# Degree sums on ScalarE: where the activations with an accumulator output put their elementwise result, and the layout of the scratch region they shared

A Trainium2 kernel in raw Bass, reviewed for correctness before it was run.

## The reference

~~~python
import numpy as np
import jax
import jax.numpy as jnp
def _softmax(x, axis=-1):
    return jax.nn.softmax(x, axis=axis)
def _gelu(x):
    return jax.nn.gelu(x, approximate=True)
def _silu(x):
    return jax.nn.silu(x)
def _sigmoid(x):
    return jax.nn.sigmoid(x)
def _layernorm(x, axis=-1, eps=1e-05):
    m = jnp.mean(x, axis=axis, keepdims=True)
    v = jnp.var(x, axis=axis, keepdims=True)
    return (x - m) / jnp.sqrt(v + eps)
def _scatter_add(tgt, idx, src, axis=0):
    return tgt.at[idx].add(src)
def _segment_sum(src, seg, n):
    return jax.ops.segment_sum(src, seg, n)
kernel_name = 'mk_gnn_preln_d2_gnn_r8_71c7cb'
def setup_inputs(seed: int=0):
    np.random.seed(seed)
    _w = jnp.asarray
    def _rec_inputs():
        import jax
        import jax.numpy as jnp
        _gk = jax.random.key(seed)
        x = -0.0002928 + 1 * jax.random.normal(jax.random.fold_in(_gk, 1), (1024, 512), jnp.float32)
        src = jax.random.randint(jax.random.fold_in(_gk, 2), (16384,), 0, 1024, jnp.int32)
        dst = jnp.minimum((1024 * jax.random.uniform(jax.random.fold_in(_gk, 3), (16384,)) ** 2.0).astype(jnp.int32), 8191)
        _o = jnp.argsort(dst, stable=True)
        src = src[_o]
        dst = dst[_o]
        return (x, src, dst)
    x, src, dst = _rec_inputs()
    def _L0_gnn_setup():
        import jax, jax.numpy as jnp
        import numpy as np
        NEG = -1000000.0
        key = jax.random.key(seed)
        ks = jax.random.split(key, 8)
        N, D_IN, D_Q, D_K, E = (1024, 512, 512, 512, 32768)
        s = 1.0 / np.sqrt(D_IN)
        return {'x': jax.random.normal(ks[0], (N, D_IN), dtype=jnp.float32), 'edge_index': jax.random.randint(ks[1], (2, E), 0, N, dtype=jnp.int64), 'Wq': jax.random.normal(ks[2], (D_IN, D_Q), dtype=jnp.float32) * s, 'bq': jax.random.normal(ks[3], (D_Q,), dtype=jnp.float32) * 0.01, 'Wk': jax.random.normal(ks[4], (D_IN, D_K), dtype=jnp.float32) * s, 'bk': jax.random.normal(ks[5], (D_K,), dtype=jnp.float32) * 0.01, 'Wv': jax.random.normal(ks[6], (D_IN, D_K), dtype=jnp.float32) * s, 'bv': jax.random.normal(ks[7], (D_K,), dtype=jnp.float32) * 0.01}
    _L0_gnn_all = _L0_gnn_setup()
    _L0_gnn_in = {k: v for k, v in _L0_gnn_all.items() if k in ('Wq', 'bq', 'Wk', 'bk', 'Wv', 'bv')}
    del _L0_gnn_all
    def _L1_gnn_setup():
        import jax, jax.numpy as jnp
        import numpy as np
        N = 1250
        E = 20000
        IN_C = 512
        HID = 512
        OUT_C = 512
        BN_EPS = 1e-05
        key = jax.random.key(seed)
        ks = jax.random.split(key, 8)
        x = jax.random.normal(ks[0], (N, IN_C), dtype=jnp.float32)
        src = jax.random.randint(ks[1], (E,), 0, N)
        off = jax.random.randint(ks[2], (E,), 1, N)
        dst = (src + off) % N
        edge_index = jnp.stack([src, dst]).astype(jnp.int64)
        W1 = jax.random.normal(ks[3], (IN_C, HID), dtype=jnp.float32) * (1.0 / np.sqrt(IN_C))
        b1 = jnp.zeros((HID,), dtype=jnp.float32)
        gamma = jnp.ones((HID,), dtype=jnp.float32)
        beta = jnp.zeros((HID,), dtype=jnp.float32)
        W2 = jax.random.normal(ks[4], (HID, OUT_C), dtype=jnp.float32) * (1.0 / np.sqrt(HID))
        b2 = jnp.zeros((OUT_C,), dtype=jnp.float32)
        return {'x': x, 'W1': W1, 'b1': b1, 'gamma': gamma, 'beta': beta, 'W2': W2, 'b2': b2, 'edge_index': edge_index}
    _L1_gnn_all = _L1_gnn_setup()
    _L1_gnn_in = {k: v for k, v in _L1_gnn_all.items() if k in ('W1', 'b1', 'gamma', 'beta', 'W2', 'b2')}
    del _L1_gnn_all
    return {'x': x, 'src': src, 'dst': dst, 'L0_gnn_Wq': _L0_gnn_in['Wq'], 'L0_gnn_bq': _L0_gnn_in['bq'], 'L0_gnn_Wk': _L0_gnn_in['Wk'], 'L0_gnn_bk': _L0_gnn_in['bk'], 'L0_gnn_Wv': _L0_gnn_in['Wv'], 'L0_gnn_bv': _L0_gnn_in['bv'], 'L1_gnn_W1': _L1_gnn_in['W1'], 'L1_gnn_b1': _L1_gnn_in['b1'], 'L1_gnn_gamma': _L1_gnn_in['gamma'], 'L1_gnn_beta': _L1_gnn_in['beta'], 'L1_gnn_W2': _L1_gnn_in['W2'], 'L1_gnn_b2': _L1_gnn_in['b2']}
def reference(x, src, dst, L0_gnn_Wq, L0_gnn_bq, L0_gnn_Wk, L0_gnn_bk, L0_gnn_Wv, L0_gnn_bv, L1_gnn_W1, L1_gnn_b1, L1_gnn_gamma, L1_gnn_beta, L1_gnn_W2, L1_gnn_b2):
    import jax
    import jax.numpy as jnp
    def _L0_gnn_ref(x, edge_index, Wq, bq, Wk, bk, Wv, bv):
        import jax, jax.numpy as jnp
        import numpy as np
        NEG = -1000000.0
        q = x @ Wq + bq
        k = x @ Wk + bk
        v = x @ Wv + bv
        N = x.shape[0]
        adj = jnp.zeros((N, N), dtype=x.dtype).at[edge_index[0], edge_index[1]].set(1.0)
        a = q @ k.T / jnp.sqrt(jnp.asarray(q.shape[-1], dtype=x.dtype))
        a = a * adj + (1.0 - adj) * NEG
        attn = jax.nn.softmax(a, axis=-1)
        return attn @ v
    def _L1_gnn_ref(x, W1, b1, gamma, beta, W2, b2, edge_index):
        import jax, jax.numpy as jnp
        import numpy as np
        N = 1250
        E = 20000
        IN_C = 512
        HID = 512
        OUT_C = 512
        BN_EPS = 1e-05
        n = x.shape[0]
        loops = jnp.arange(n, dtype=edge_index.dtype)
        src = jnp.concatenate([edge_index[0], loops])
        dst = jnp.concatenate([edge_index[1], loops])
        deg = jax.ops.segment_sum(jnp.ones_like(dst, dtype=x.dtype), dst, num_segments=n)
        dinv = jnp.where(deg > 0, deg ** (-0.5), 0.0)
        w = dinv[src] * dinv[dst]
        def agg(h):
            return jax.ops.segment_sum(w[:, None] * h[dst], src, num_segments=n)
        h = x @ W1 + b1
        h = agg(h)
        mu = jnp.mean(h, axis=0)
        var = jnp.var(h, axis=0)
        h = gamma * (h - mu) * jax.lax.rsqrt(var + BN_EPS) + beta
        h = jax.nn.relu(h)
        h = h @ W2 + b2
        h = agg(h)
        return h
    edge_index = jnp.stack([src, dst])
    h = jnp.maximum(_layernorm(x, axis=-1), 0.0)
    x = x + _L0_gnn_ref(h, edge_index, L0_gnn_Wq, L0_gnn_bq, L0_gnn_Wk, L0_gnn_bk, L0_gnn_Wv, L0_gnn_bv)
    h = jnp.maximum(_layernorm(x, axis=-1), 0.0)
    x = x + _L1_gnn_ref(h, L1_gnn_W1, L1_gnn_b1, L1_gnn_gamma, L1_gnn_beta, L1_gnn_W2, L1_gnn_b2, edge_index)
    return x
_drawn_inputs = setup_inputs
def setup_inputs(seed=0):
    import zlib
    import numpy as np
    out = dict(_drawn_inputs(seed))
    spreads = {'L1_gnn_b1': (0.0, 0.1),
     'L1_gnn_gamma': (1.0, 0.2),
     'L1_gnn_beta': (0.0, 0.1),
     'L1_gnn_b2': (0.0, 0.1)}
    factors = {'L0_gnn_bq': 64.0, 'L0_gnn_bk': 64.0, 'L0_gnn_bv': 6.618}
    for name, (base, spread) in spreads.items():
        noise = np.random.default_rng([zlib.crc32(name.encode()), seed]).standard_normal(out[name].shape)
        drawn = base * np.exp(spread * noise) if base else spread * noise
        out[name] = jnp.asarray(drawn.astype(out[name].dtype))
    for name, factor in factors.items():
        out[name] = (out[name] * factor).astype(out[name].dtype)
    return out
~~~

## The kernel before

This version failed with a data race:

~~~text
RaceCondition: Single-core race (core 0)
WRITE(unused) without proper synchronization with prior op WRITE(unused) which is Activation instruction #96, but this WRITE is only synchronized with Activation instructions through #91.
Prior Instruction I-562 : ACT Activation wait:S[turned]>=128 out=[dt.float16@unused_set:[[1024, 128], [1, 1024]], dt.float32@degp_set:[[8, 128], [1, 1]]] in=[dt.int16@cntD_set:[[8192, 128], [1, 1024]], 0, 1, 0] func=ActivationFunctionType.Copy  update:S[deg_sums]++1
Current Instruction I-563 : ACT Activation out=[dt.float16@unused_set:[[1024, 128], [1, 1024]], dt.float32@degp_set+1:[[8, 128], [1, 1]]] in=[dt.int16@cntD_set+1024:[[8192, 128], [1, 1024]], 0, 1, 0] func=ActivationFunctionType.Copy  update:S[deg_sums]++1
~~~

Parts that the change does not touch are left out, as marked.

~~~python
from contextlib import ExitStack
import concourse.bass as bass
from concourse import mybir
P = 128
N = 1024
D = 512
E = 16384
NT = N // P
KC = D // P
NCH = E // P
HALF = 512
WIN = 32
NWIN = N // WIN
PAIR = 2
NW = NWIN // PAIR
BLK = 8
KEYS = BLK * WIN
UNROLL = 3
PAD = 4
ROUNDS = NWIN * (2 + NCH // UNROLL)
RING = 8
ORDER = (14, 15) + tuple(range(14))
ITEM_BANKS = 6
LOADS = 2
XT = 4
P_UNIT = 32768.0
H_UNIT = 2048.0
EXACT = 4096.0
SCALE = float(D) ** -0.5
NEG = -1.0e6
EPS = 1e-5
ALU = mybir.AluOpType
ACT = mybir.ActivationFunctionType
AX = mybir.AxisListType
F32 = mybir.dt.float32
F32R = mybir.dt.float32r
BF16 = mybir.dt.bfloat16
F16 = mybir.dt.float16
I32 = mybir.dt.int32
I16 = mybir.dt.int16
def gnn_kernel(nc, x, src, dst, Wq, bq, Wk, bk, Wv, bv, W1, b1, gamma, beta, W2, b2, out):
    ctx = ExitStack()
    def sb(name, shape, dt, where=ctx):
        return where.enter_context(nc.sbuf_tensor(name, shape, dt))
    def shared(*groups):
        made = []
        for g in groups:
            s = ExitStack()
            made += [sb(name, shape, dt, s) for name, shape, dt in g]
            s.close()
        return made
    def hold(name, kib):
        sb(name, [P, 256 * kib], F32)
    hT, cnt = shared([("hT", [P, 2, KC, N], F32R)], [("cnt", [P, NT, N], F32R)])
    hold("region_hT", 32)
    M, x1 = shared([("M", [P, 2, KC, D], F32R)], [("x1", [P, NT, D], F32)])
    hold("region_M", 16)
    wB, wB_raw = shared([("wB", [P, 2, KC, D], F32R)], [("wB_raw", [P, 2, KC, D], F32)])
    hold("region_wB", 16)
    qh, qk_raw, key_oh = shared(
        [("qh", [P, NT, 2, KC * P], F32R)],
        [("qk_raw", [P, 2, KC, D], F32), ("key_oh", [P, RING, UNROLL, KEYS], BF16)])
    hold("region_qh", 32)
    WT, pT, h16, h16T, w_row, unused, cntD, _, hrow, g32 = shared(
        [("WT", [P, 2, 2, KC, D], F32R)],
        [("pT", [P, 2, NT, P], F32R), ("h16", [P, 2, D], F16), ("h16T", [P, 2, KC, P], F16), ("w_row", [P, D], F32),
         ("unused", [P, N], F16), ("cntD", [P, NT, NT, P], I16)],
        [("pT_place", [P, 2, 2, NT, P], F32R), ("hrow", [P, KC, D], F32)],
        [("g32", [P, KC, N], F32)])
    hold("region_WT", 32)
    v, zT, edge_i, edge_f, dst_low, src_low, steps, chunk1, hit, reach = shared(
        [("v", [P, NT, 2, D], F32R)], [("zT", [P, 2, KC, N], F32R)],
        [("edge_i", [P, 2, P], I32), ("edge_f", [P, 2, P], F32), ("dst_low", [P, P], I32), ("src_low", [P, P], I32), ("steps", [P, 2, P], F32), ("chunk1", [P, 2, NCH], F32),
         ("hit", [P, 2, NCH], F32), ("reach", [P, 2, NCH], F32)])
    hold("region_v", 32)
    T = sb("T", [P, 2, N], F32)
    cntT = sb("cntT", [P, NT, N], I16)
    xt = sb("xt", [P, XT, D], F32)
    ht, iota = shared([("ht", [P, D], F32)], [("iota", [P, KEYS], F16)])
    hold("region_ht", 2)
    vb, iota_s, scol = shared([("vb", [P, 2, D], F32)],
                              [("iota_s", [P, P, UNROLL], F16), ("scol", [P, NCH + PAD], F16)])
    hold("region_vb", 4)
    p16T, p16, src_oh = shared([("p16T", [P, 2, NT, P], F16), ("p16", [P, 2, N], F16)],
                               [("src_oh", [P, RING, P, UNROLL], BF16)])
    hold("region_p16T", 8)
    kcol = sb("kcol", [P, NCH + PAD], F32)
    hnT, res, res_h = shared(
        [("hnT", [P, 2, KC * P], F32R)],
        [("res", [P, HALF], F32R), ("res_h", [P, 2, P], F32R)])
    hold("region_hnT", 4)
    bias_row = sb("bias_row", [P, 2, D], F32)
    ident = sb("ident", [P, P], F32)
    identb = sb("identb", [P, P], BF16)
    zerob = sb("zerob", [P, P], BF16)
    half_pow = sb("half_pow", [P, NT], F32)
    bcol = sb("bcol", [P, 2, KC], F32)
    uw = sb("uw", [P, 2, KC], F32)
    bqbk = sb("bqbk", [P, 1], F32)
    hw = sb("hw", [P, 2, NT], F32)
    fill = sb("fill", [P, NT], F32)
    win0 = sb("win0", [P, 2], F32)
    ext = sb("ext", [P, 2], F32)
    lim = sb("lim", [P, 5], F32)
    lohi = sb("lohi", [1, NWIN], I32)
    xsum = sb("xsum", [P, 2, NT], F32)
    lnc = sb("lnc", [P, 4, NT], F32)
    degp = sb("degp", [P, NT], F32)
    deg = sb("deg", [P, NT], F32)
    dinv = sb("dinv", [P, NT], F32)
    degm = sb("degm", [P, 3], F32)
    flag = sb("flag", [1, 1], I32)
    smx = sb("smx", [P, 4, NT], F32)
    bnst = sb("bnst", [P, 2, 6], F32)
    bnag = sb("bnag", [P, NT, 2], F32)
    lnb = sb("lnb", [P, 3, NT], F32)
    bnc = sb("bnc", [P, 4, KC], F32)
    ps = ctx.enter_context(nc.psum_tensor("ps", [P, 8, HALF], F32))
    bank = lambda b: ps[:, b, :]
    sem_names = """
    ident_zeroed ident_ready zeros_ready pad_ready iota_ready tables_ready consts
    dst_in src_in ext_ready ext_ps edge_f_ready ecol_ps ecol_ready lim_ready lim_ps bounds_ready
    x_in0 x_in1 x_in2 x_in3 qk_bias_in bcol_in bias_in b1_in
    Wk_in0 Wk_in1 Wq_in0 Wq_in1 wB_in0 wB_in1 w_hi w_lo
    x_sums x_means x_squares ln_coef h_ready item_ps item_hi item_lo uw_ready fill_ready
    onehots onehots_used c_done c16 turned loops_added deg_sums
    deg_ready degm_ready degm_ps flag_ready dinv_ready
    s_ps mask_set masked top_ready exp_done rinv_ready p16_hi p16_lo p16_hi_in p16_lo_in p_hi p_lo pv_ps xb_ready x1_ready
    bn_ready ln2_coef h2_ready h16_hi h16_lo h16_hi_in h16_lo_in h2T_hi h2T_lo w1_ps h1_tmp h1_hi h1_lo
    cnt_act cnt_dve bc_ps bc_ready agg1_ps g_ready g_stats z_coef z_ready z_hi z_lo
    w2_ps h2b_tmp h2b_hi h2b_lo agg2_ps out_ready out_done0 out_done1 out_done2 out_done3
    res_ready res_used pool_step dve_step
    """.split()
    S = {n: ctx.enter_context(nc.semaphore(n)) for n in sem_names}
    K, Q = 0, 1
    start = {("t", K, 0): 4, ("t", K, 1): 5, ("t", K, 2): 6, ("t", K, 3): 7, ("t", Q, 0): 2, ("t", Q, 1): 3,
             ("t", Q, 2): 4, ("t", Q, 3): 5, ("m", 0, 0): 6, ("m", 1, 0): 7, ("m", 2, 0): 2, ("m", 3, 0): 3,
             ("h", 0, 0): 4, ("h", 1, 0): 5, ("h", 2, 0): 6, ("h", 3, 0): 7}
    ahead = [[], [], [("v", 0, 0), ("v", 1, 0)], [("v", 2, 0), ("h", 4, 0)], [("v", 3, 0), ("h", 5, 0)],
             [("h", 6, 0), ("h", 7, 0)], [("v", 4, 0)], [("v", 5, 0)], [("v", 6, 0)], [("v", 7, 0)], [("q", 0, 0)],
             [("q", 0, 1)], [("q", 0, 2), ("w", 0, 0)], [("q", 0, 3)], [], []]
    final = {("q", 1, c): 4 + c for c in range(KC)}
    items = list(start) + sum(ahead, []) + list(final)
    nth = lambda item: items.index(item) + 1
    item_bank = lambda item: start.get(item, final.get(item, 2 + (items.index(item) - len(start)) % ITEM_BANKS))
    last_in = lambda b, end: max([n for n, other in enumerate(items[:end], 1) if item_bank(other) == b] + [0])
    row_of = lambda t: T[:, t // 2, t % 2 * D:(t % 2 + 1) * D] if t < KC else hrow[:, t - KC, :]
    def item_dest(item, part):
        what, n, c = item
        if what == "h":
            return hT[:, part, :, n * P:(n + 1) * P]
        if what == "t":
            return WT[:, n, part, :, c * P:(c + 1) * P]
        if what == "m":
            return M[:, part, n, :]
        if what == "w":
            return w_row[:, :]
        if what == "q":
            return qh[:, 4 * n:4 * n + 4, part, c * P:(c + 1) * P]
        return v[:, n, part, :]
    def item_ps(item):
        ps_ = bank(item_bank(item))
        if item[0] in "ht":
            return ps_.rearrange("p (k n) -> p k n", k=KC)
        return ps_.rearrange("p (t n) -> p t n", t=4) if item[0] == "q" else ps_
    weights = [(Wv, wB, wB_raw, "wB_in", 16), (W1, wB, wB_raw, "wB_in", 32), (W2, wB, wB_raw, "wB_in", 48)]
    w_hi_count = lambda i, j: i * LOADS + j + 1
    def weight_load(i, j, what):
        k = KC // LOADS
        w, raw = weights[i][1:3]
        at, part = {"hi": (w, 0), "lo": (w, 1), "raw": (raw, 1)}[what]
        return at[:, part, j * k:(j + 1) * k, :]
    half_of_qk = lambda n, j: qk_raw[:, n, j * KC // LOADS:(j + 1) * KC // LOADS, :]
    half_in_dram = lambda w, j: w.rearrange("(k p) n -> p k n", p=P)[:, j * KC // LOADS:(j + 1) * KC // LOADS, :]
    ACT_COUNTS, DVE_COUNTS = (0, 1, 2, 3), (4, 5, 6, 7)
    block = ctx.enter_context(nc.Block())
    @block.sync
    def _(sp):
        sp.dma_start(edge_i[:, 0, :], dst.rearrange("(c j) -> c j", j=P)).then_inc(S["dst_in"], 16)
        sp.dma_start(edge_i[:, 1, :], src.rearrange("(c j) -> c j", j=P)).then_inc(S["src_in"], 16)
        def load_x(n):
            if XT <= n < NT + XT:
                sp.wait_ge(S["h_ready"], n - XT + 1)
            if n >= NT + XT:
                sp.wait_ge(S["x1_ready"], n - NT - XT + 1)
            sp.dma_start(xt[:, n % XT, :], x[(n % NT) * P:(n % NT + 1) * P, :]).then_inc(S[f"x_in{n % XT}"], 16)
        def turn_counts(t):
            if t == 0:
                sp.wait_ge(S["c16"], NW)
                sp.wait_ge(S["fill_ready"], 1)
            sp.dma_start_transpose(cntD[:, :, t, :], cntT[:, t, :]).then_inc(S["turned"], 16)
        def load_w(i):
            k = KC // LOADS
            for j in range(LOADS):
                sp.dma_start(weight_load(i, j, "raw"), weights[i][0].rearrange("(k p) n -> p k n", p=P)[
                    :, j * k:(j + 1) * k, :]).then_inc(S[f"{weights[i][3]}{j}"], 16)
        for j in range(LOADS):
            sp.dma_start(half_of_qk(Q, j), half_in_dram(Wq, j)).then_inc(S[f"Wq_in{j}"], 16)
        for t in range(XT):
            load_x(t)
        load_w(0)
        for t in range(XT, NT):
            load_x(t)
        for i, b in ((K, bq), (Q, bk)):
            sp.dma_start(bias_row[:, i, :], b.rearrange("(o n) -> o n", o=1).to_broadcast([P, D])).then_inc(S["qk_bias_in"], 16)
        for i, b in enumerate((gamma, beta)):
            sp.dma_start(bcol[:, i, :], b.rearrange("(c p) -> p c", p=P),
                         allow_slow_non_contiguous=True).then_inc(S["bcol_in"], 16)
        for t in range(XT):
            load_x(NT + t)
        sp.wait_ge(S["item_ps"], nth(("v", NT - 1, 0)))
        load_w(1)
        sp.wait_ge(S["uw_ready"], 4)
        sp.dma_start(bias_row[:, 0, :], bv.rearrange("(o n) -> o n", o=1).to_broadcast([P, D])).then_inc(S["bias_in"], 16)
        sp.dma_start(bias_row[:, 1, :], b1.rearrange("(o n) -> o n", o=1).to_broadcast([P, D])).then_inc(S["b1_in"], 16)
        def turn_p(t, part, split, done, landed):
            sp.wait_ge(S[split], t + 1)
# ... lines 218 to 220 left out
        def turn_h2(t, part, split, done, landed):
            sp.wait_ge(S[split], t + 1)
            if t >= 1:
                sp.wait_ge(S[done], t)
            sp.dma_start_transpose(h16T[:, part, :, :], h16[:, part, :]).then_inc(S[landed], 16)
        for t in range(KC):
            turn_counts(t)
# ... lines 228 to 278 left out
            pool.wait_ge(S["x_squares"], t + 2)
            step(pool.tensor_scalar(lnc[:, 1, p], xsum[:, 1, p], 1.0 / D, EPS, ALU.mult, ALU.add))
            step(pw(lnc[:, 2, p], lnc[:, 1, p], 2))
            pool.tensor_tensor(lnc[:, 3, p], lnc[:, 0, p], lnc[:, 2, p], ALU.mult).then_inc(S["ln_coef"], 2)
        for t in range(0, NT, 2):
            ln1(t)
        pool.wait_ge(S["deg_ready"], 1)
        pw(dinv[:, :], deg[:, :], NT).then_inc(S["dinv_ready"], 1)
        def add_bv(t):
            n = NT + t
            if t == 0:
                pool.wait_ge(S["bias_in"], 16)
            pool.wait_ge(S[f"x_in{n % XT}"], 16 * (n // XT + 1))
            pool.tensor_tensor(xt[:, n % XT, :], xt[:, n % XT, :], bias_row[:, 0, :], ALU.add).then_inc(S["xb_ready"], 1)
        def ln2_coef(t):
            pool.wait_ge(S["bn_ready"], t + 1)
            step(pool.tensor_scalar(lnb[:, 0, t:t + 1], bnag[:, t, 1:2], 1.0, EPS, ALU.mult, ALU.add))
            step(pw(lnb[:, 1, t:t + 1], lnb[:, 0, t:t + 1], 1))
            pool.tensor_scalar(lnb[:, 2, t:t + 1], bnag[:, t, 0:1], lnb[:, 1, t:t + 1], -1.0, ALU.mult,
                               ALU.mult).then_inc(S["ln2_coef"], 1)
        for t in range(XT):
            add_bv(t)
        for t in range(NT):
            ln2_coef(t)
            if t + XT < NT:
                add_bv(t + XT)
        for c in range(KC):
            pool.wait_ge(S["g_stats"], c + 1)
            step(pool.tensor_scalar(bnc[:, 0, c:c + 1], bnag[:, c, 1:2], 1.0, EPS, ALU.mult, ALU.add))
            step(pw(bnc[:, 1, c:c + 1], bnc[:, 0, c:c + 1], 1))
            if c == 0:
                pool.wait_ge(S["bcol_in"], 32)
            step(pool.tensor_tensor(bnc[:, 2, c:c + 1], bnc[:, 1, c:c + 1], bcol[:, 0, c:c + 1], ALU.mult))
            step(pool.tensor_tensor(bnc[:, 0, c:c + 1], bnag[:, c, 0:1], bnc[:, 2, c:c + 1], ALU.mult))
            pool.tensor_tensor(bnc[:, 3, c:c + 1], bcol[:, 1, c:c + 1], bnc[:, 0, c:c + 1],
                               ALU.subtract).then_inc(S["z_coef"], 1)
    @block.scalar
    def _(act):
        for j in range(LOADS):
            act.dma_start(half_of_qk(K, j), half_in_dram(Wk, j)).then_inc(S[f"Wk_in{j}"], 16)
        def split_w(i, loads=range(LOADS)):
            for j in loads:
                act.wait_ge(S[f"{weights[i][3]}{j}"], weights[i][4])
                act.activation(weight_load(i, j, "hi"), weight_load(i, j, "raw"),
                               ACT.Copy).then_inc(S["w_hi"], 1)
        def stats(t):
            if t == KC:
                act.wait_ge(S["item_ps"], nth(("m", KC - 1, 0)))
            for u in (t, t + 1):
                act.wait_ge(S[f"x_in{u % XT}"], 16 * (u // XT + 1))
                act.activation(row_of(u), xt[:, u % XT, :], ACT.Copy, accum_out=xsum[:, 0, u:u + 1]).then_inc(S["x_sums"], 1)
            act.wait_ge(S["x_sums"], t + 2)
            act.activation(lnc[:, 0, t:t + 2], xsum[:, 0, t:t + 2], ACT.Copy, scale=-1.0 / D).then_inc(S["x_means"], 2)
            act.wait_ge(S["x_means"], t + 2)
            for u in (t, t + 1):
                act.activation(row_of(u), xt[:, u % XT, :], ACT.Square, bias=lnc[:, 0, u:u + 1],
                               accum_out=xsum[:, 1, u:u + 1]).then_inc(S["x_squares"], 1)
        def layer_norm(t):
            act.wait_ge(S["ln_coef"], t + 1)
            act.activation(row_of(t), xt[:, t % XT, :], ACT.Relu,
                           bias=lnc[:, 3, t:t + 1], scale=lnc[:, 2, t:t + 1]).then_inc(S["h_ready"], 1)
        def counts(i):
            targets = slice(PAIR * WIN * ORDER[i], PAIR * WIN * (ORDER[i] + 1))
            act.wait_ge(S["c_done"], i + 1)
            act.activation(cntT[:, :, targets].rearrange("p b (w t) -> p w b t", w=PAIR),
                           ps[:, i % 2, :].rearrange("p (w b t) -> p w b t", w=PAIR, b=BLK), ACT.Copy).then_inc(S["c16"], 1)
        def hi_of(item):
            what, n, c = item
            act.wait_ge(S["item_ps"], nth(item))
            if what == "q":
                if item == ("q", 0, 0):
                    act.wait_ge(S["uw_ready"], 4)
                if item == ("q", 1, 0):
                    act.wait_ge(S["c_done"], NW)
                act.activation(item_dest(item, 0), item_ps(item), ACT.Identity,
                               bias=uw[:, 0, c:c + 1]).then_inc(S["item_hi"], 1)
            else:
                act.activation(item_dest(item, 0), item_ps(item), ACT.Copy).then_inc(S["item_hi"], 1)
        def mask_fill(t):
            if t == 0:
                act.wait_ge(S["fill_ready"], 1)
            if t >= 2:
                act.wait_ge(S["p16_lo"], t - 1)
            act.activation(T[:, t % 2, :], zerob[:, 0:1].to_broadcast([P, N]), ACT.Identity,
                           bias=fill[:, t:t + 1]).then_inc(S["mask_set"], 1)
        for item in list(start)[:8]:
            hi_of(item)
        stats(0)
        hi_of(("m", 0, 0))
        split_w(0, (0,))
        stats(2)
        hi_of(("m", 1, 0))
        split_w(0, (1,))
        for t in range(KC):
            layer_norm(t)
        for item in list(start)[10:]:
            hi_of(item)
        for i in range(NW):
            for item in ahead[i]:
                hi_of(item)
            if i == 2:
                for t in range(KC, NT):
                    layer_norm(t)
            counts(i)
            if i == 1:
                stats(4)
                stats(6)
        hi_of(("q", 1, 0))
        mask_fill(0)
        mask_fill(1)
        def softmax_exp(t):
            act.wait_ge(S["top_ready"], t + 1)
            act.activation(T[:, t % 2, :], T[:, t % 2, :], ACT.Exp, bias=smx[:, 1, t:t + 1], scale=SCALE,
                           accum_out=smx[:, 2, t:t + 1]).then_inc(S["exp_done"], 1)
        def p16_hi(t):
            act.wait_ge(S["exp_done"], t + 1)
            if t >= 1:
                act.wait_ge(S["p16_hi_in"], 16 * t)
            act.activation(p16[:, 0, :], T[:, t % 2, :], ACT.Copy, scale=P_UNIT).then_inc(S["p16_hi"], 1)
        def p_hi(t):
            act.wait_ge(S["p16_hi_in"], 16 * (t + 1))
            if t >= 1:
                act.wait_ge(S["pv_ps"], t)
            act.activation(pT[:, 0, :, :], p16T[:, 0, :, :], ACT.Copy, scale=1.0 / P_UNIT).then_inc(S["p_hi"], 1)
        def h2_relu(t):
            act.wait_ge(S["ln2_coef"], t + 1)
            if t >= 1:
                act.wait_ge(S["h16_lo"], t)
            act.activation(ht[:, :], x1[:, t, :], ACT.Relu, bias=lnb[:, 2, t:t + 1],
                           scale=lnb[:, 1, t:t + 1]).then_inc(S["h2_ready"], 1)
        def h2T_hi(t):
            act.wait_ge(S["h16_hi_in"], 16 * (t + 1))
            if t >= 1:
                act.wait_ge(S["w1_ps"], t)
            act.activation(hnT[:, 0, :], h16T[:, 0, :, :].rearrange("p k n -> p (k n)"), ACT.Copy,
                           scale=1.0 / H_UNIT).then_inc(S["h2T_hi"], 1)
        def h16_hi(t):
            act.wait_ge(S["h2_ready"], t + 1)
            if t >= 1:
                act.wait_ge(S["h16_hi_in"], 16 * t)
            act.activation(h16[:, 0, :], ht[:, :], ACT.Copy, scale=H_UNIT).then_inc(S["h16_hi"], 1)
        def h1_hi(t):
            act.wait_ge(S["h1_tmp"], t + 1)
            act.activation(qh[:, t, 0, :], vb[:, t % 2, :], ACT.Copy, scale=dinv[:, t:t + 1]).then_inc(S["h1_hi"], 1)
        def count_parts(blocks):
            for b in blocks:
                act.activation(cnt[:, b, :].rearrange("p (s n) -> p s n", n=P), cntD[:, b, :, :], ACT.Copy).then_inc(S["cnt_act"], 1)
        def degrees(blocks):
            act.wait_ge(S["turned"], 16 * NT)
            for b in blocks:
                act.activation(unused[:, :], cntD[:, b, :, :].rearrange("p t n -> p (t n)"), ACT.Copy,
                               accum_out=degp[:, b:b + 1]).then_inc(S["deg_sums"], 1)
        for i in range(NT + 3):
            if i >= NT:
                h1_hi(i - 3)
            if i == NT:
                count_parts(ACT_COUNTS[3:])
            if 1 <= i < NT - 1:
                mask_fill(i + 1)
            if 2 <= i <= NT:
                p_hi(i - 1)
            if 2 <= i <= NT + 1:
                h2_relu(i - 2)
                h16_hi(i - 2)
            if 2 <= i <= NT + 1:
                h2T_hi(i - 2)
            if i < NT:
                softmax_exp(i)
            if i == 1:
                p_hi(0)
            if i == 3:
                act.wait_ge(S["dinv_ready"], 1)
            if 3 <= i < NT:
                h1_hi(i - 3)
            if i < NT:
                p16_hi(i)
            if i == 0:
                hi_of(("q", 1, 1))
                split_w(1)
            if i == 1:
                hi_of(("q", 1, 2))
                hi_of(("q", 1, 3))
                degrees(range(KC))
            if i == 2:
                degrees(range(KC, NT))
            if i == NT + 1:
                act.wait_ge(S["bc_ps"], 1)
                act.activation(T[:, 1, :], ps[:, 4:6, :].rearrange("p a n -> p (a n)"),
                               ACT.Copy).then_inc(S["bc_ready"], 1)
            if i == NT - 1:
                act.wait_ge(S["s_ps"], NT)
                act.wait_ge(S["loops_added"], NT)
                count_parts(ACT_COUNTS[:3])
        split_w(2)
        for c in range(KC):
            act.wait_ge(S["z_coef"], c + 1)
            act.activation(g32[:, c, :], g32[:, c, :], ACT.Relu, bias=bnc[:, 3, c:c + 1],
                           scale=bnc[:, 2, c:c + 1]).then_inc(S["z_ready"], 1)
            act.wait_ge(S["z_ready"], c + 1)
            act.activation(zT[:, 0, c, :], g32[:, c, :], ACT.Copy).then_inc(S["z_hi"], 1)
        for t in range(NT):
            act.wait_ge(S["h2b_tmp"], t + 1)
            act.activation(qh[:, t, 0, :], vb[:, t % 2, :], ACT.Copy, scale=dinv[:, t:t + 1]).then_inc(S["h2b_hi"], 1)
    @block.vector
    def _(dve):
        n_steps = [0]
        def step(ins):
            n_steps[0] += 1
            ins.then_inc(S["dve_step"], 1)
            dve.wait_ge(S["dve_step"], n_steps[0])
        dve.memset(scol[:, NCH:], -1.0)
        dve.memset(kcol[:, NCH:], -1.0).then_inc(S["pad_ready"], 1)
        dve.wait_ge(S["dst_in"], 16)
        dve.tensor_reduce(ext[:, 0:1], edge_i[:, 0, :], AX.X, ALU.min)
        dve.tensor_reduce(ext[:, 1:2], edge_i[:, 0, :], AX.X, ALU.max).then_inc(S["ext_ready"], 1)
        step(dve.tensor_scalar(dst_low[:, :], edge_i[:, 0, :], WIN - 1, None, ALU.bitwise_and))
        step(dve.scalar_tensor_tensor(out=steps[:, 0, :], in0=dst_low[:, :], scalar=1.0 / BLK - 1.0, in1=edge_i[:, 0, :],
                                      op0=ALU.mult, op1=ALU.add))
        dve.wait_ge(S["src_in"], 16)
        step(dve.tensor_scalar(src_low[:, :], edge_i[:, 1, :], P - 1, None, ALU.bitwise_and))
        step(dve.scalar_tensor_tensor(out=steps[:, 1, :], in0=src_low[:, :], scalar=-1.0, in1=edge_i[:, 1, :],
                                      op0=ALU.mult, op1=ALU.add))
        dve.scalar_tensor_tensor(out=edge_f[:, 0, :], in0=steps[:, 1, :], scalar=float(WIN) / (P * BLK), in1=steps[:, 0, :],
                                 op0=ALU.mult, op1=ALU.add)
        dve.tensor_copy(edge_f[:, 1, :], src_low[:, :]).then_inc(S["edge_f_ready"], 1)
        dve.wait_ge(S["tables_ready"], 1)
        dve.wait_ge(S["ext_ps"], 1)
        low, high = (bank(1)[:, a * P:(a + 1) * P] for a in range(2))
        step(dve.tensor_scalar(hit[:, 0, :], low, win0[:, 1:2], None, ALU.is_le))
        step(dve.scalar_tensor_tensor(out=hit[:, 1, :], in0=high, scalar=win0[:, 0:1], in1=hit[:, 0, :], op0=ALU.is_ge,
                                      op1=ALU.mult))
        step(dve.tensor_tensor(reach[:, :, :], hit[:, 1:2, :].to_broadcast([P, 2, NCH]), chunk1[:, :, :], ALU.mult))
        step(dve.tensor_reduce(lim[:, 0:2], reach[:, :, :], AX.X, ALU.max))
        step(dve.tensor_scalar(lim[:, 2:3], lim[:, 1:2], 1.0, -1.0, ALU.max, ALU.mult))
        step(dve.scalar_tensor_tensor(out=lim[:, 3:4], in0=lim[:, 2:3], scalar=float(NCH + 1), in1=lim[:, 0:1], op0=ALU.add,
                                      op1=ALU.max))
        dve.scalar_tensor_tensor(out=lim[:, 4:5], in0=lim[:, 3:4], scalar=256.0, in1=lim[:, 2:3], op0=ALU.mult,
                                 op1=ALU.add).then_inc(S["lim_ready"], 1)
        def add_loops(b):
            dve.tensor_tensor(cntD[:, b, b, :], cntD[:, b, b, :], identb[:, :],
                              ALU.add).then_inc(S["loops_added"], 1)
        def split_w(i, j):
            dve.wait_ge(S["w_hi"], w_hi_count(i, j))
            dve.tensor_tensor(weight_load(i, j, "lo"), weight_load(i, j, "raw"),
                              weight_load(i, j, "hi").bitcast(F32), ALU.subtract).then_inc(S["w_lo"], 1)
        def lo_of(item):
            what, n, c = item
            dve.wait_ge(S["item_hi"], nth(item))
            hi = item_dest(item, 0).bitcast(F32)
            if what == "w":
                times_w_row((0, 1)).then_inc(S["item_lo"], 1)
            elif what == "q":
                dve.scalar_tensor_tensor(out=item_dest(item, 1), in0=item_ps(item),
                                         scalar=uw[:, 0, c:c + 1], in1=hi, op0=ALU.add,
                                         op1=ALU.subtract).then_inc(S["item_lo"], 1)
            else:
                dve.tensor_tensor(item_dest(item, 1), item_ps(item), hi, ALU.subtract).then_inc(S["item_lo"], 1)
        made = dve.alloc_register("made")
        dve.reg_mov(made, 0)
        dve.wait_ge(S["pad_ready"], 1)
        dve.wait_ge(S["iota_ready"], 1)
        dve.wait_ge(S["consts"], 1)
        def bounds_of(i):
            return [dve.value_load(lohi[0:1, win:win + 1], min_val=256, max_val=257 * NCH)
                    for win in (PAIR * ORDER[i], PAIR * ORDER[i] + 1)]
        def onehots(i, bounds):
            for a in range(PAIR):
                win = PAIR * ORDER[i] + a
                with dve.Fori(bounds[a] & (NCH - 1), bounds[a] >> 8, UNROLL) as c:
                    k = dve.snap(made, min_val=0, max_val=ROUNDS)
                    slot = k & (RING - 1)
                    dve.wait_ge(S["onehots_used"], k + 1)
                    for j in range(UNROLL):
                        dve.tensor_scalar(key_oh[:, bass.ds(slot, 1), j, :].rearrange("p a n -> p (a n)"), iota[:, :],
                                          kcol[:, bass.ds(c + j, 1)], -float(KEYS * win), ALU.subtract, ALU.is_equal)
                    dve.tensor_tensor(src_oh[:, bass.ds(slot, 1), :, :].rearrange("p a n u -> p (a n) u"), iota_s[:, :, :],
                                      scol[:, bass.ds(c, UNROLL)].rearrange("p (o u) -> p o u", o=1).to_broadcast(
                                          [P, P, UNROLL]), ALU.is_equal).then_inc(S["onehots"], 1)
                    dve.reg_add(made, made, 1)
        def columns_of_biases(n, ks):
            if (n, ks) == (K, (0, 1)):
                dve.wait_ge(S["qk_bias_in"], 32)
            for k in ks:
                ins = dve.scalar_tensor_tensor(out=qk_raw[:, n, k, :], in0=qk_raw[:, n, k, :], scalar=1.0,
                                               in1=bias_row[:, n, :], op0=ALU.mult, op1=ALU.mult,
                                               accum_out=uw[:, n, k:k + 1])
            if (n, ks) == (Q, (2, 3)):
                ins = dve.scalar_tensor_tensor(out=bias_row[:, 0, :], in0=bias_row[:, 0, :], scalar=1.0,
                                               in1=bias_row[:, 1, :], op0=ALU.mult, op1=ALU.mult, accum_out=bqbk[:, 0:1])
            ins.then_inc(S["uw_ready"], 1)
        def times_w_row(blocks):
            for t in blocks:
                ins = dve.scalar_tensor_tensor(out=row_of(t), in0=row_of(t), scalar=1.0, in1=w_row[:, :], op0=ALU.mult,
                                               op1=ALU.mult, accum_out=hw[:, 0, t:t + 1])
            return ins
        def mask_level():
            step(dve.tensor_scalar(hw[:, 1, :], hw[:, 0, :], bqbk[:, 0:1], -1.0, ALU.add, ALU.mult))
            dve.tensor_scalar(fill[:, :], hw[:, 1, :], NEG / SCALE, None, ALU.add).then_inc(S["fill_ready"], 1)
        early = list(start)
        for item in early[:2]:
            lo_of(item)
# ... lines 580 to 643 left out
        def p_lo(t):
            dve.wait_ge(S["p16_lo_in"], 16 * (t + 1))
            if t >= 1:
                dve.wait_ge(S["pv_ps"], t)
            dve.tensor_scalar(pT[:, 1, :, :], p16T[:, 1, :, :], 1.0 / P_UNIT, None, ALU.mult).then_inc(S["p_lo"], 1)
        def residual(t):
            n = NT + t
# ... lines 651 to 659 left out
        def h2T_lo(t):
            dve.wait_ge(S["h16_lo_in"], 16 * (t + 1))
            if t >= 1:
                dve.wait_ge(S["w1_ps"], t)
            dve.tensor_scalar(hnT[:, 1, :], h16T[:, 1, :, :].rearrange("p k n -> p (k n)"), 1.0 / H_UNIT, None,
                              ALU.mult).then_inc(S["h2T_lo"], 1)
        def h16_lo(t):
            dve.wait_ge(S["h16_hi"], t + 1)
            if t >= 1:
                dve.wait_ge(S["h16_lo_in"], 16 * t)
            dve.scalar_tensor_tensor(out=h16[:, 1, :], in0=ht[:, :], scalar=H_UNIT, in1=h16[:, 0, :], op0=ALU.mult,
                                     op1=ALU.subtract).then_inc(S["h16_lo"], 1)
        def h1_tmp(t):
# ... lines 673 to 679 left out
        def count_parts(blocks):
            for b in blocks:
                dve.tensor_copy(cnt[:, b, :].rearrange("p (s n) -> p s n", n=P), cntD[:, b, :, :]).then_inc(S["cnt_dve"], 1)
        dve.wait_ge(S["b1_in"], 16)
        for i in range(NT + 3):
# ... lines 685 to 729 left out
        def z_lo(c):
            dve.wait_ge(S["z_hi"], c + 1)
            dve.tensor_tensor(zT[:, 1, c, :], g32[:, c, :], zT[:, 0, c, :].bitcast(F32),
                              ALU.subtract).then_inc(S["z_lo"], 1)
        dve.wait_ge(S["flag_ready"], 1)
        large = dve.value_load(flag[0:1, 0:1], min_val=0, max_val=1)
        def rest_of_counts(g, cols, h_cols=None):
            with dve.If(large > 0):
                with dve.Fori(0, NT) as d:
# ... lines 739 to 743 left out
                    dve.tensor_tensor(res[:, 0:w].rearrange("p (s n) -> p s n", n=P),
                                      cntD[:, bass.ds(d, 1), cols.start // P:cols.stop // P, :].rearrange(
                                          "p t s n -> p (t s) n"),
                                      cnt[:, bass.ds(d, 1), cols].rearrange("p t (s n) -> p (t s) n", n=P).bitcast(F32),
# ... lines 748 to 750 left out
        for c in range(KC):
            for n in range(2):
                g = 2 * c + n
                rest_of_counts(g, slice(n * HALF, (n + 1) * HALF), slice(c * P, (c + 1) * P))
                dve.wait_ge(S["agg1_ps"], g + 1)
                dve.tensor_tensor(g32[:, c, n * HALF:(n + 1) * HALF], bank(g),
                                  T[:, 1, n * HALF:(n + 1) * HALF], ALU.mult).then_inc(S["g_ready"], 1)
                dve.wait_ge(S["g_ready"], g + 1)
                step(dve.bn_stats(bnst[:, n, :], g32[:, c, n * HALF:(n + 1) * HALF]))
            dve.bn_aggr(bnag[:, c, :], bnst[:, :, :]).then_inc(S["g_stats"], 1)
            dve.wait_ge(S["g_stats"], c + 1)
# ... lines 762 to 785 left out
    def _(pe):
# ... lines 787 to 804 left out
        def make(item):
# ... lines 806 to 831 left out
            for k in range(KC):
# ... lines 833 to 835 left out
                elif what == "m":
                    m = three(bank(item_bank(item)), lambda a: WT[:, Q, a, k, n * P:(n + 1) * P],
                              lambda a: WT[:, K, a, k, :], k == 0, k == KC - 1)
                else:
                    m = three(bank(item_bank(item)), lambda a: M[:, a, k, c * P:(c + 1) * P],
# ... lines 841 to 899 left out
        def weighted_v(t):
# ... lines 901 to 904 left out
            for k in range(NT):
                m = three(bank(4), lambda a: pT[:, a, k, :], lambda a: v[:, k, a, :], k == 0, k == NT - 1)
            m.then_inc(S["pv_ps"], 1)
        def times_w1(t):
# ... lines 909 to 1021 left out
_INS = ["x", "src", "dst", "L0_gnn_Wq", "L0_gnn_bq", "L0_gnn_Wk", "L0_gnn_bk", "L0_gnn_Wv", "L0_gnn_bv",
        "L1_gnn_W1", "L1_gnn_b1", "L1_gnn_gamma", "L1_gnn_beta", "L1_gnn_W2", "L1_gnn_b2"]
def kernel(**inputs):
# ... lines 1025 to 1029 left out
    for name in _INS:
        a = np.ascontiguousarray(inputs[name])
        arrays[name + "_in"] = a
        args.append(nc.dram_tensor(name + "_in", a.shape, mybir.dt.from_np(a.dtype), kind="ExternalInput").ap())
    args.append(nc.dram_tensor("out_0", (N, D), F32, kind="ExternalOutput").ap())
# ... lines 1035 to 1038 left out
~~~

## The change

Each node's degree is the row sum of the turned count matrix `cntD`, taken by a ScalarE Copy whose `accum_out` fills one column of `degp`. The elementwise result is not wanted, and a scratch tile common to all eight activations put unordered writes on the same bytes. Each activation now copies its own block of `cntD` onto itself, so no two of them write the same place. A placeholder of the same size keeps `cntD` at its old offset in the region.

~~~diff
--- before.py
+++ after.py
@@ -60,12 +60,12 @@
     qh, qk_raw, key_oh = shared(
         [("qh", [P, NT, 2, KC * P], F32R)],
         [("qk_raw", [P, 2, KC, D], F32), ("key_oh", [P, RING, UNROLL, KEYS], BF16)])
     hold("region_qh", 32)
-    WT, pT, h16, h16T, w_row, unused, cntD, _, hrow, g32 = shared(
+    WT, pT, h16, h16T, w_row, _, cntD, _, hrow, g32 = shared(
         [("WT", [P, 2, 2, KC, D], F32R)],
         [("pT", [P, 2, NT, P], F32R), ("h16", [P, 2, D], F16), ("h16T", [P, 2, KC, P], F16), ("w_row", [P, D], F32),
-         ("unused", [P, N], F16), ("cntD", [P, NT, NT, P], I16)],
+         ("unused", [P, D], F32), ("cntD", [P, NT, NT, P], I16)],
         [("pT_place", [P, 2, 2, NT, P], F32R), ("hrow", [P, KC, D], F32)],
         [("g32", [P, KC, N], F32)])
     hold("region_WT", 32)
     v, zT, edge_i, edge_f, dst_low, src_low, steps, chunk1, hit, reach = shared(
@@ -425,9 +425,9 @@
                 act.activation(cnt[:, b, :].rearrange("p (s n) -> p s n", n=P), cntD[:, b, :, :], ACT.Copy).then_inc(S["cnt_act"], 1)
         def degrees(blocks):
             act.wait_ge(S["turned"], 16 * NT)
             for b in blocks:
-                act.activation(unused[:, :], cntD[:, b, :, :].rearrange("p t n -> p (t n)"), ACT.Copy,
+                act.activation(cntD[:, b, :, :], cntD[:, b, :, :], ACT.Copy,
                                accum_out=degp[:, b:b + 1]).then_inc(S["deg_sums"], 1)
         for i in range(NT + 3):
             if i >= NT:
                 h1_hi(i - 3)
~~~

## The check

The check is the build for the chip, then a run in the instruction-level simulator with its race detector on. The run must end, and the outputs must be finite and agree with the reference within bounds. The ways it can end:

A. it passes
B. a data race: two accesses to the same memory (SBUF, PSUM or DRAM) that nothing orders, a PSUM bank conflict among them
C. a semaphore race: a wait that different increments can meet, or an increment or clear that is not ordered with a wait and can change what the wait sees
D. deadlock or hang: instructions wait on each other for ever, whether the build finds the cycle, the simulator stops, or the run times out
E. NaN or inf turns up in an output or on the way
F. wrong values: finite, but they differ from the reference by more than the check allows
G. a read of memory that was never written or still holds another tile's data, or an access out of bounds
H. the build refuses the kernel: no space, an operand or instruction that the hardware rules do not allow, or a check of the builder such as low-precision accumulation
I. the chip stops the program with an error

## The review, before the run

**Region layout.** The second group under `region_WT` takes, per partition, `pT` 8 KiB, `h16` 2, `h16T` 2, `w_row` 2, the placeholder 2 and `cntD` 16, in all 32 KiB. The placeholder goes from 1024 × 2 bytes to 512 × 4 bytes, so `cntD` still starts at 16 KiB. `shared` yields 1 + 6 + 2 + 1 = 10 tensors and ten names receive them. The first `_` is never used, and `g32` (0 to 16 KiB) now overlaps one live tensor fewer. Safe.

**The reported race.** Activation `b` now writes only `cntD[:, b, :, :]`, which is 1024 int16 elements at offset 1024·b, and only `degp[:, b:b + 1]`. The eight outputs are disjoint, so the write-after-write on the scratch is gone. Input and output of one instruction are the same elements in the same order. `softmax_exp` already works in place on `T` with an accumulator.

**ScalarE write against the transposing DMAs.** `turn_counts(t)` writes `cntD[:, :, t, :]`, so every block `b` receives bytes from all eight DMAs. `act.wait_ge(S["turned"], 16 * NT)` waits for 128 = 8 × 16, the full count. The earlier run passed this wait, so it can be met.

**ScalarE write against `hrow`.** `hrow` covers 16 to 24 KiB, which is `cntD` blocks 0 to 3. The DMAs already wait for `c16 >= NW` and `fill_ready`, and ScalarE comes after the DMAs. No new hazard.

**ScalarE write against VectorE.** This place deserves the least trust. `add_loops` reads and writes `cntD[:, b, b, :]` and carries no wait itself; its call site is not shown. ScalarE does not wait for `loops_added` before `degrees`, so VectorE has to be ordered after the degree activations first, for instance by a wait for `deg_sums`.

That requirement already held when `degrees` only read `cntD`, since a read against an unordered VectorE write is also a race. No visible ScalarE or Pool code forms `deg` from `degp`, so VectorE very probably does, and that needs all eight `deg_sums`. If `add_loops` follows that wait, the new writes are covered with no added semaphore.

**Later readers of `cntD`.** ScalarE's `count_parts(ACT_COUNTS[:3])` runs after `act.wait_ge(S["loops_added"], NT)`, and block 3 follows at `i == NT`. The chain is ScalarE `deg_sums`, VectorE wait, `loops_added`, ScalarE wait. It orders the engine's own earlier writes even though engine order alone does not satisfy the detector. VectorE's `count_parts` and `rest_of_counts` rest on the same `deg_sums` wait.

The new writes end in iterations 1 and 2. ScalarE's first copy out of `cntD` is in iteration 7. The attention mask needs rows by source, which is `cntT`, so it should not meet these writes.

**Counts.** `deg_sums` still rises by 4 at `i == 1` and 4 at `i == 2`, in all 8. No wait moved, so no new cycle of waits can arise.

**Numerics.** Counts are small integers. About 1/32 of the 16384 edges, some 512, fall on node 0, spread over 1024 sources, so entries are single digits. int16 to fp32 to int16 under Copy is exact, and `counts` already writes int16 this way. The Trainium skill's "ScalarE activation tables: per-element evaluation and per-set limits" says the accumulator adds the fp32 results along the free dimension. Sums of this size are exact and do not depend on the elementwise output dtype.

**Operand form.** The operands are now `[P, 8, 128]` where they were flattened to `[P, 1024]`. The visible accumulating calls use two-dimensional operands, so this needs `accum_out` to sum both free dimensions into one column. The block is contiguous, and plain Copies of three-dimensional slices already occur. The accumulator is fp32 and the earlier fp16 output built, so refusal is unlikely. Summing only the last axis would give a shape error or wrong degrees.

**Remaining exposure.** The earlier run stopped at the second degree activation, so later iterations are not vouched for by it. The visible reuse of `T`, `p16`, `h16`, `hnT` and `pT` is guarded by matching counts.

Chances: A 0.74, B 0.12, C 0.01, D 0.03, E 0.01, F 0.05, G 0.01, H 0.03, I 0.00.

Forecast: A

## The result

The version deadlocked.

~~~text
DeadlockException: Deadlock detected!
simulate(): machine quiescent with 11 timeline(s) still parked — deadlock:
  core 0 I-109: parked on SemWait { wait: SyncWait { sync_type: semaphore, id: 169, ant_name: Some("x1_ready"), wait_mode: sem_ge_imm, wait_value: Some(1), wait_reg: None }, receive_overhead_ns: 0 }
  core 0 I-265: parked on SemWait { wait: SyncWait { sync_type: semaphore, id: 150, ant_name: Some("deg_ready"), wait_mode: sem_ge_imm, wait_value: Some(1), wait_reg: None }, receive_overhead_ns: 35 }
  core 0 I-267: parked on DeviceAcquire { device: Engine { engine: Pool, component: WAIT_STAGE }, role: OTHER, parts: DeviceParts { mask: 65535, mode: 0 } }
  core 0 I-3370: parked on SemWait { wait: SyncWait { sync_type: semaphore, id: 168, ant_name: Some("xb_ready"), wait_mode: sem_ge_imm, wait_value: Some(1), wait_reg: None }, receive_overhead_ns: 11 }
  core 0 I-572: parked on SemWait { wait: SyncWait { sync_type: semaphore, id: 171, ant_name: Some("ln2_coef"), wait_mode: sem_ge_imm, wait_value: Some(1), wait_reg: None }, receive_overhead_ns: 8 }
  core 0 I-574: parked on DeviceAcquire { device: Engine { engine: Activation, component: WAIT_STAGE }, role: OTHER, parts: DeviceParts { mask: 65535, mode: 0 } }
  core 0 I-576: parked on DeviceAcquire { device: Engine { engine: Activation, component: WAIT_STAGE }, role: OTHER, parts: DeviceParts { mask: 65535, mode: 0 } }
  core 0 I-578: parked on DeviceAcquire { device: Engine { engine: Activation, component: WAIT_STAGE }, role: OTHER, parts: DeviceParts { mask: 65535, mode: 0 } }
  core 0 I-580: parked on DeviceAcquire { device: Engine { engine: Activation, component: WAIT_STAGE }, role: OTHER, parts: DeviceParts { mask: 65535, mode: 0 } }
  core 0 I-6924: parked on SemWait { wait: SyncWait { sync_type: semaphore, id: 166, ant_name: Some("p_lo"), wait_mode: sem_ge_imm, wait_value: Some(2), wait_reg: None }, receive_overhead_ns: 12 }
  Core 0: DVE waits for PL, PL waits for DVE.
  The program has branches, so an instruction said to be still to come may never run.
  Core 0: DVE is stuck at I-3370 (EventSemaphore, just before kernel.py:654): xb_ready (Sem168) is 0 and must be >= 1. PL I-268 (TensorTensor, kernel.py:292) would add 1, but comes 2 instructions after I-265, where PL is stuck; 7 more instructions would add to it.
  Core 0: PL is stuck at I-265 (TensorTensor, kernel.py:252): deg_ready (Sem150) is 0 and must be >= 1. DVE I-3419 (TensorScalarPtr, kernel.py:619) would add 1, but comes 27 instructions after I-3370, where DVE is stuck.
[cut]
~~~

## The repair

A later version passed the same check. Against the failing version:

~~~diff
--- before.py
+++ after.py
@@ -276,35 +276,36 @@
             pool.wait_ge(S["pool_step"], n_steps[0])
         def ln1(t):
             p = slice(t, t + 2)
             pool.wait_ge(S["x_squares"], t + 2)
             step(pool.tensor_scalar(lnc[:, 1, p], xsum[:, 1, p], 1.0 / D, EPS, ALU.mult, ALU.add))
             step(pw(lnc[:, 2, p], lnc[:, 1, p], 2))
             pool.tensor_tensor(lnc[:, 3, p], lnc[:, 0, p], lnc[:, 2, p], ALU.mult).then_inc(S["ln_coef"], 2)
         for t in range(0, NT, 2):
             ln1(t)
-        pool.wait_ge(S["deg_ready"], 1)
-        pw(dinv[:, :], deg[:, :], NT).then_inc(S["dinv_ready"], 1)
         def add_bv(t):
             n = NT + t
             if t == 0:
                 pool.wait_ge(S["bias_in"], 16)
             pool.wait_ge(S[f"x_in{n % XT}"], 16 * (n // XT + 1))
             pool.tensor_tensor(xt[:, n % XT, :], xt[:, n % XT, :], bias_row[:, 0, :], ALU.add).then_inc(S["xb_ready"], 1)
         def ln2_coef(t):
             pool.wait_ge(S["bn_ready"], t + 1)
             step(pool.tensor_scalar(lnb[:, 0, t:t + 1], bnag[:, t, 1:2], 1.0, EPS, ALU.mult, ALU.add))
             step(pw(lnb[:, 1, t:t + 1], lnb[:, 0, t:t + 1], 1))
             pool.tensor_scalar(lnb[:, 2, t:t + 1], bnag[:, t, 0:1], lnb[:, 1, t:t + 1], -1.0, ALU.mult,
                                ALU.mult).then_inc(S["ln2_coef"], 1)
         for t in range(XT):
             add_bv(t)
         for t in range(NT):
+            if t == 2:
+                pool.wait_ge(S["deg_ready"], 1)
+                pw(dinv[:, :], deg[:, :], NT).then_inc(S["dinv_ready"], 1)
             ln2_coef(t)
             if t + XT < NT:
                 add_bv(t + XT)
         for c in range(KC):
             pool.wait_ge(S["g_stats"], c + 1)
             step(pool.tensor_scalar(bnc[:, 0, c:c + 1], bnag[:, c, 1:2], 1.0, EPS, ALU.mult, ALU.add))
             step(pw(bnc[:, 1, c:c + 1], bnc[:, 0, c:c + 1], 1))
             if c == 0:
                 pool.wait_ge(S["bcol_in"], 32)
~~~

## Which parts matter

Each of these was run through the same check:

- only the part of the repair at lines 285 to 286 (from `pool.wait_ge(S["deg_ready"], 1)`) of the failing version: deadlocked, as before
- only the part of the repair at lines 302 to 302 (from `ln2_coef(t)`) of the failing version: deadlocked, as before

## Why

**The fault.** GpSimd waits for the degrees before it does work that must happen before the degrees can exist. The Pool block runs `ln1`, then these lines:

`pool.wait_ge(S["deg_ready"], 1)`
`pw(dinv[:, :], deg[:, :], NT).then_inc(S["dinv_ready"], 1)`

Only after them come `add_bv`, the visible source of `xb_ready`, and `ln2_coef`.

**The cycle the tool prints.** On GpSimd, I-265 waits for `deg_ready` >= 1, and I-268 (`add_bv`, which would raise `xb_ready`) comes later. On VectorE, I-3370 waits for `xb_ready` >= 1 just before kernel.py:654, apparently inside `residual`, whose body is left out above. I-3419 at line 619, which would raise `deg_ready`, comes 27 instructions later. So VectorE waits for a GpSimd instruction behind I-265, and GpSimd waits for a VectorE instruction behind I-3370. Both semaphores stay below 1.

**A probable second cycle, through ScalarE.** The only ScalarE wait for `ln2_coef` >= 1 is `h2_relu(0)`, so I-572 belongs to it, in trip `i == 2`. In that trip `h2_relu(i - 2)` stands before `degrees(range(KC, NT))`, which fills columns 4 to 7 of `degp`. GpSimd raises `ln2_coef` only after its `deg_ready` wait, and `pw` then reads all eight columns of `deg`. If `deg` is formed from all of `degp`, a line left out above, moving the VectorE operation ahead of `residual` would not have been enough (not run).

**The other parked engines.** The DMA queue's `x1_ready` >= 1 fits `load_x(12)`, where 12 - 8 - 4 + 1 = 1. `p_lo` >= 2 needs `p_lo(1)`, which VectorE has not reached. These two look like consequences.

**The change.** It did not create the cycle. The Pool lines and the order of the ScalarE trips are the same in both versions. The earlier run ended at I-563, a degree activation of trip `i == 1`, so it never reported on `h2_relu(0)`. Writing `cntD` onto itself removed that report and exposed the wait order. That the older version would also have hung without the race is read from the code, not run.

**The repair.** It moves the two lines to `if t == 2:` in the `ln2_coef` loop. GpSimd now does `add_bv(0)` to `add_bv(3)`, `ln2_coef(0)`, `add_bv(4)`, `ln2_coef(1)` and `add_bv(5)` before it waits for `deg_ready`. VectorE gets its `xb_ready`. ScalarE gets the `ln2_coef` that lets it reach the second half of `degrees`. `dinv_ready` is still raised for ScalarE's `act.wait_ge(S["dinv_ready"], 1)` at `i == 3`. In that trip `h2_relu(1)` precedes the wait and needs `ln2_coef` >= 2, which `ln2_coef(1)` supplies.

The repair cures the fault: the order of dependencies changes, and no check is weakened.

**The parts.** Each half alone deadlocked. With only the deletion, no visible line raises `dinv_ready`, so ScalarE should stop at its wait in `i == 3`. With only the insertion, the old wait still stands first. Their messages are not printed, so these two mechanisms are inferred. The runs show that the move needs both ends.

**Not settled.** Whether `t == 1` or `t == 3` would also work was not run and cannot be read off, since the VectorE schedule between `residual` and line 619 is left out. The tool's report is cut, so it does not confirm the ScalarE cycle as a separate one.

## On a chip

The kernel would hang on a chip too. The cycle lies in the order of each engine's own instructions, and the Trainium skill's "Debugging Trainium Hangs" lists an unsatisfiable set of semaphore waits among the causes of kernel hangs. No chip run is shown.

## The review in hindsight

The step that fell short is "No wait moved, so no new cycle of waits can arise." The sentence holds, since the change created no cycle, but letting it settle the question of deadlock assumed that the old order of waits was sound. The earlier run had stopped at the second degree activation, which the review itself noted: "later iterations are not vouched for by it". What followed checked only the guards on reused buffers, and never walked the waits across engines.

The review also held the needed premise, that forming `deg` "needs all eight `deg_sums`". From there the visible code suffices. `degrees(range(KC, NT))` comes after `h2_relu(0)` in trip `i == 2`. `h2_relu(0)` waits for `ln2_coef` >= 1. On GpSimd `ln2_coef(0)` comes after `pool.wait_ge(S["deg_ready"], 1)`. If VectorE forms `deg` as the review supposed, that closes a cycle through ScalarE, GpSimd and VectorE.

The shorter cycle the tool printed depends on VectorE lines left out above, and no blame attaches to missing that one. The findings on the race, the region layout and the disjoint outputs agree with the run, which got past the old stop.

## What to carry to other kernels

When a change removes the error that ended the last run, treat all code after that point as never run, including lines the change does not touch. Walk each engine in program order, and for every wait ask which instruction raises the semaphore and what that engine must pass first. Where one stage's work is split over loop trips, check that no other engine waits for the whole result ahead of work that the later trips need. Move a misplaced wait together with the work it guards: here deleting the early pair of lines alone, or adding the later pair alone, still deadlocked.
